# Graph layer: edge messages, degree-scaled sums, node MLP, RMS and layer norm

A Trainium2 kernel in raw Bass, and a series of changes to it. Each change is traced through the code, then its result is given.

Pool gathers source rows, TensorE and ScalarE run the edge network, VectorE forms messages and degrees, and per-tile sums go through a DRAM scratch tensor. Pool then scatters those sums into agg_d and, once per group r, adds the group's tail rows with an accumulating join counted on fin_added. The node phase walks blocks of 2048 rows in four steps each: sync loads x and agg_d rows, TensorE transposes and multiplies them, and the other engines apply the norms and fill the output slots on. Every engine runs its own program, several of them partly in unrolled Fori loops, and only semaphore counts order one engine after another. Ring buffers such as xsc, z and on are reused by step or block number, and the eight PSUM banks are handed over by the same counts.

## The inputs

The reference program's inputs, by name, type and shape:

~~~text
x: float32 [100000, 128]
src: int32 [50000]
dst: int32 [50000]
edge_attr_64: float32 [50000, 64]
L0_gnn_W1n: float32 [128, 128]
L0_gnn_b1n: float32 [128]
L0_gnn_W2n: float32 [128, 128]
L0_gnn_b2n: float32 [128]
L0_gnn_W1e: float32 [64, 128]
L0_gnn_b1e: float32 [128]
L0_gnn_W2e: float32 [128, 128]
L0_gnn_b2e: float32 [128]
L0_gnn_gin_eps: float32 []
L0_gnn_rms_w: float32 [128]
~~~

## The kernel

This version passes the check below. Parts that the changes do not touch are left out, as marked.

~~~python
import concourse.bass as bass
from concourse import mybir
from contextlib import ExitStack
class Count:
    def __init__(self, i, per, base):
        self.i, self.per, self.base = i, per, base
    def __add__(self, k):
        return Count(self.i, self.per, self.base + k)
    def __sub__(self, k):
        return Count(self.i, self.per, self.base - k)
    def __mul__(self, k):
        return Count(self.i, self.per * k, self.base * k)
    def __floordiv__(self, k):
        assert self.per % k == 0
        return Count(self.i, self.per // k, self.base // k)
    def value(self):
        return self.i * self.per + self.base
def build(nc, x, src, dst, edge_attr, W1n, b1n, W2n, b2n, W1e, b1e, W2e, b2e, gin_eps, rms_w, out):
    f32 = mybir.dt.float32
    bf16 = mybir.dt.bfloat16
    f16 = mybir.dt.float16
    i32 = mybir.dt.int32
    ALU = mybir.AluOpType
    ACT = mybir.ActivationFunctionType
    AXIS = mybir.AxisListType
    P = 128
    N, D = x.shape
    E, ED = edge_attr.shape
    RMS_EPS = 1.1920929e-07
    EPS_FLOOR = 1e-12
    LN_EPS = 1e-05
    TB = 4
    W = TB * P
    G, GB = 7, 14
    GT = GB * TB
    BATCHES = G * GB
    T = BATCHES * TB
    PAD = T * P - E
    PAD_P, PAD_K = PAD // GT, PAD % GT
    assert 0 < PAD < GT * P and PAD_K > 0 and PAD_P + 1 <= 16
    NO_NODE = 2 * N
    XS, XF = 40, 8
    SR = 4
    EB, ER = 2, 4
    LB = 4
    DR = 4
    TEMPS = 8
    SKIP = 1000000.0
    BIG = 65536.0
    RB = 4 * TB
    RELOADS = -(-T // RB)
    EARLY = 4
    HIGH = -(-N // P)
    assert HIGH % 2 == 0
    PICK = HIGH // 2
    DIGIT = 2048
    assert E < 65504 and (N + P) * 2 < 2 ** 24
    BN = 16
    ROWS = P * BN
    SPB = BN // TB
    BLOCKS = -(-N // ROWS)
    STEPS = SPB * BLOCKS
    STARTS = [max(N - ROWS * (i + 1), 0) for i in range(BLOCKS)]
    LAST_P = STARTS[-2] // BN
    assert STARTS[-2] % BN == 0 and 96 < LAST_P < P
    XR, AR = 4, 4
    RR, ZR = 4, 16
    OUT_LAG = 6
    OR = 4
    SPLIT = BLOCKS - 4
    LONE, ROUND = 34, SPB * XR
    BOTH = LONE + 3 * ROUND
    SA, SF = BOTH - 7, BOTH - 18
    agg_d = nc.dram_tensor("agg_scratch", (N + P, D), f32)
    agg_rows = agg_d[:, :]
    low_d = nc.dram_tensor("src_low_scratch", (T * P,), f16)
    ends_d = nc.dram_tensor("ends_scratch", (3 * G * P,), f32)
    sums_d = nc.dram_tensor("sums_scratch", (BATCHES * P, TB * D), f32)
    with ExitStack() as ctx:
        def sb(name, shape, dt=f32):
            return ctx.enter_context(nc.sbuf_tensor(name, shape, dt))
        def sem(name):
            return ctx.enter_context(nc.semaphore(name))
        def sems(name, n):
            return [sem(f"{name}{i}") for i in range(n)]
# ... lines 86 to 110 left out
        starts_f = sb("starts_f", [1, BLOCKS])
        waits_f = sb("waits_f", [1, BLOCKS])
        waits_i = sb("waits_i", [1, BLOCKS], i32)
        counting = ctx.enter_context(ExitStack())
        def sb(name, shape, dt=f32):
            return counting.enter_context(nc.sbuf_tensor(name, shape, dt))
# ... lines 117 to 122 left out
        def sb(name, shape, dt=f32):
            return ctx.enter_context(nc.sbuf_tensor(name, shape, dt))
# ... lines 125 to 129 left out
        def sb(name, shape, dt=f32):
            return early.enter_context(nc.sbuf_tensor(name, shape, dt))
# ... lines 132 to 169 left out
        def groups(a):
            return a.rearrange("p (r k) -> p r k", r=G)
# ... lines 172 to 174 left out
        def sb(name, shape, dt=f32):
            return digits.enter_context(nc.sbuf_tensor(name, shape, dt))
# ... lines 177 to 182 left out
        def sb(name, shape, dt=f32):
            return setting.enter_context(nc.sbuf_tensor(name, shape, dt))
# ... lines 185 to 187 left out
        def sb(name, shape, dt=f32):
            return early.enter_context(nc.sbuf_tensor(name, shape, dt))
# ... lines 190 to 196 left out
        def sb(name, shape, dt=f32):
            return persistent.enter_context(nc.sbuf_tensor(name, shape, dt))
# ... lines 199 to 220 left out
        ps = [ctx.enter_context(nc.psum_tensor(f"bank{i}", [P, 512], f32)) for i in range(8)]
# ... lines 222 to 300 left out
        q_ready = sem("q_ready")
        z_ready = sem("z_ready")
        stats_ready = sem("stats_ready")
        parts_ready = sem("parts_ready")
        between_ready = sem("between_ready")
        total_ready = sem("total_ready")
        variance_ready = sem("variance_ready")
        mean_ready = sem("mean_ready")
        spread_ready = sem("spread_ready")
        rstd_ready = sem("rstd_ready")
        offset_ready = sem("offset_ready")
        pe_passed = sem("pe_passed")
        pool_passed = sem("pool_passed")
        on_main = sem("on_main")
        on_act = sem("on_act")
        on_late = sem("on_late")
        block = ctx.enter_context(nc.Block())
        def at(n):
            return n.value() if isinstance(n, Count) else n
        def need(eng, s, value):
            assert not isinstance(value, Count) or value.base > 0
            if not (isinstance(value, int) and value <= 0):
                eng.wait_ge(s, at(value))
        def run(eng, first, rounds, unroll, step):
            with eng.Fori(0, rounds) as i:
                for u in range(first, first + unroll):
                    step(Count(i, unroll, u), u)
            return first + rounds * unroll
        def apart(eng, passed):
            eng.sem_inc(passed, 1)
        def live(n, total):
            return not isinstance(n, int) or 0 <= n < total
        def column(a, t):
            return a[:, bass.ds(at(t), 1)]
        CONSTS = 9
        ZERO_FIRST, ZERO_MORE, ZERO_THEN = 8, 14, 20
        ZERO_AHEAD = len(agg_zeroed)
        ZERO_BLOCKS = N // ROWS
        ZERO_DMAS = ZERO_BLOCKS + 2
        ZERO_REST = (N + P - ZERO_BLOCKS * ROWS) // BN
        assert (N + P - ZERO_BLOCKS * ROWS) % BN == 0 and 112 < ZERO_REST < P
        SRC_REST, DST_LOADS, WEIGHTS = G - 2 + 3, G - 2 + 6, 8
        COUNTS = (0, 1, 6, 7)
        FIN_LAG = 6
        def of_edge(r, p=0, k=0):
            return (G - 1 - r) * GT * P - PAD + p * GT + k
        def runs_of(edges, at_edge, rows, n):
            return bass.AP(edges.tensor, at_edge, [[GT, rows], [1, n]])
        def stores(s, batches):
            return 16 * len(range(s, batches, SR))
        def scatters(q):
            return sum(t % GT < GT - 1 for k in range(q % 2, q, 2) for t in range(k * RB, min((k + 1) * RB, T)))
        def in_group_order(a, i):
            return a[STARTS[i]:STARTS[i] + ROWS, :].rearrange("(p c) d -> p c d", p=P)
        def late(B):
            return isinstance(B, int) and B >= BLOCKS - 2
        def scaled_steps(n, u, lag, near):
            if not isinstance(n, int) or n < STEPS + 4:
                return [(n - lag, u - lag)] if live(n - lag, STEPS) else []
            def reached(i):
                return min(STEPS + 4 - lag + 2 * (i - STEPS - 4), i - near)
            return [(m, m) for m in range(reached(n), min(reached(n + 1), STEPS))]
        def act_tiles(B):
            return (2, 3) if isinstance(B, int) and (SPLIT <= B < BLOCKS - 2 or B == BLOCKS - 1) else (3,)
        def main_tiles(B):
            return (0, 1) if isinstance(B, int) and B >= SPLIT else (0, 1, 2)
        def late_tiles(B):
            return (2,) if B == BLOCKS - 2 else (0, 1)
        MAIN = STEPS - SPB
        def place(m, u):
            B, w = m // SPB, u // SPB
            return B, w % XR, (w + 1) % AR, u % SPB * TB
        def store_step(eng, k):
            B, o, c = BLOCKS - 1, (BLOCKS - 1) % OR, k * TB
            eng.wait_ge(on_late, SPB + k + 1)
            eng.wait_ge(on_act, B * SPB + k + 1)
            rows = out[0:STARTS[-2], :].rearrange("(p c) d -> p c d", c=BN)
            eng.dma_start(rows[0:96, c:c + TB, :], on[0:96, o, c:c + TB, :]).then_inc(out_sent[o], 16)
            eng.dma_start(rows[96:LAST_P, c:c + TB, :], on[96:LAST_P, o, c:c + TB, :]).then_inc(out_sent[o], 16)
        @block.sync
        def _(sp):
# ... lines 382 to 445 left out
            for c in range(4, BATCHES // EB):
                edge_loads(c)
                if c % 2 == 0 and c // 2 * LB < BATCHES:
                    row_loads(c // 2)
            for s in range(SR):
                sp.wait_ge(stored[s], stores(s, (G - 1) * GB))
            sp.dma_start(tails[:, :, :], bass.AP(sums_d, ((GB - 1) * P * TB + TB - 1) * D,
                                                 [[TB * D, P], [GB * P * TB * D, G - 1], [1, D]])).then_inc(tails_in, 16)
            def load_x(i):
                need(sp, z_ready, (i - XR + 1) * SPB)
                sp.dma_start(xn[:, i % XR, :, :], in_group_order(x, i)).then_inc(xn_in[i % XR], 16)
            def load_sums(i):
                joins = sp.value_load(waits_i[0:1, i:i + 1], min_val=16, max_val=16 * G)
                need(sp, cT_done, (i - AR + 1) * SPB)
                sp.wait_ge(fin_added, joins)
                sp.dma_start(ag[:, (i + 1) % AR, :, :], in_group_order(agg_d, i)).then_inc(ag_in[(i + 1) % AR], 16)
            sp.wait_ge(waits_ready, 1)
            sp.wait_ge(msg_ready, XS + XS)
            for k in range(ZERO_AHEAD):
# ... lines 465 to 469 left out
            sp.wait_ge(msg_ready, BATCHES)
            for i in range(BLOCKS + OUT_LAG):
                if 2 <= i < BLOCKS:
                    load_sums(i)
                if XR <= i < BLOCKS:
                    load_x(i)
                C, o = i - OUT_LAG, (i - OUT_LAG) % OR
# ... lines 477 to 479 left out
                elif C >= 0:
                    sp.wait_ge(on_main, (C + 1) * SPB)
                    sp.wait_ge(on_act, (C + 1) * SPB)
                    if late(C):
                        sp.wait_ge(on_late, SPB)
                    sp.dma_start(in_group_order(out, C), on[:, o, :, :]).then_inc(out_sent[o], 16)
            for o in range(OR):
                blocks = len(range(o, BLOCKS, OR))
                sp.wait_ge(out_sent[o], 16 * (blocks + (2 * SPB - 1) * int((BLOCKS - 1) % OR == o)))
        @block.gpsimd
        def _(pool):
# ... lines 491 to 501 left out
            COUNT_LEAD, MIX_LEAD = 16, 3
            def gather(b):
                if b == XS - TEMPS:
                    pool.wait_ge(lists_ready, 1)
                if b < XS - TEMPS:
                    need(pool, counted, min(BATCHES, b * TB - COUNT_LEAD))
                elif b < XS:
                    need(pool, m_done, b - (XS - TEMPS) - MIX_LEAD)
                else:
                    pool.wait_ge(msg_ready, b - XS + 1)
                if b * TB == GT:
                    pool.wait_ge(src_rest, 16 * SRC_REST)
                need(pool, xs_in[b % XF], b // XF * 16 * TB)
                for j in range(TB):
                    t = b * TB + j
                    pool.indirect_dma_start(out=xs[:, b % XS, j, :], out_offset=None, in_=x,
                                            in_offset=bass.IndirectOffsetOnAxis(ap=src_x[:, t:t + 1], axis=0)
                                            ).then_inc(xs_in[b % XF], 16)
            def refill(q):
                batches = min((q + 1) * RB, T) // TB
                for s in range(SR):
                    pool.wait_ge(stored[s], stores(s, batches))
                need(pool, scattered[q % 2], 16 * scatters(q))
                n = batches - q * RB // TB
                pool.dma_start(reload[:, q % 2, 0:n * TB, :].rearrange("p (b j) d -> p b (j d)", j=TB),
                               bass.AP(sums_d, q * P * RB * D, [[TB * D, P], [P * TB * D, n], [1, TB * D]])
                               ).then_inc(reloaded[q % 2], 16)
            def scatter(t):
                q, c = t // RB, t % RB
                if c == 0:
                    pool.wait_ge(reloaded[q % 2], 16 * (q // 2 + 1))
                if t % GT < GT - 1:
                    pool.indirect_dma_start(out=agg_rows,
                                            out_offset=bass.IndirectOffsetOnAxis(ap=sca_i[:, t:t + 1], axis=0),
                                            in_=reload[:, q % 2, c, :], in_offset=None,
                                            bounds_check=N - 1, oob_is_err=False).then_inc(scattered[q % 2], 16)
                if c == RB // 2 and q + 1 < RELOADS:
                    refill(q + 1)
            def join(r):
                q = ((r + 1) * GT - 1) // RB
                for k in (q, q - 1):
                    n = sum(t % GT < GT - 1 for t in range(k * RB, min((k + 1) * RB, (r + 1) * GT)))
                    pool.wait_ge(scattered[k % 2], 16 * (scatters(k) + n))
                pool.wait_ge(fin_scaled, r + 1)
                need(pool, fin_added, 16 * r)
                pool.indirect_dma_start(out=agg_rows, out_offset=bass.IndirectOffsetOnAxis(ap=fin_i[:, r:r + 1], axis=0),
                                        in_=joined[:, r, :], in_offset=None, bounds_check=N + P - 1,
                                        oob_is_err=True, compute_op=ALU.add).then_inc(fin_added, 16)
            for b in range(4):
                gather(b)
            pool.iota(low_i[:, :], pattern=[[P, 2]], base=0, channel_multiplier=1).then_inc(consts, 1)
            pool.iota(fin_no_i[:, :], pattern=[[1, 1]], base=N, channel_multiplier=1).then_inc(consts, 1)
            pool.iota(starts_i[:, :], pattern=[[-ROWS, BLOCKS]], base=N - ROWS, channel_multiplier=0).then_inc(consts, 1)
            pool.memset(ones_b[:, :], 1.0).then_inc(consts, 1)
            pool.memset(step_m[:, :], 0.0).then_inc(step_set, 1)
# ... lines 557 to 560 left out
            for k, (fill, base) in enumerate(((0.5, 0), (-0.5, 1), (0.5, 1 - P))):
                pool.wait_ge(step_set, 3 + k)
                pool.affine_select(out=step_m[:, :], in_=step_m[:, :], compare_op=ALU.not_equal, fill=fill, base=base,
                                   pattern=[[-1, P]], channel_multiplier=1).then_inc(step_set, 1)
            for b in range(4, XS):
                gather(b)
            BEFORE, BESIDE, EARLY_AT = 10, 150, 300
            for b in range(XS, BATCHES):
                gather(b)
                if b == XS:
                    for k in range(ZERO_AHEAD):
                        pool.wait_ge(agg_zeroed[k], 16 * len(range(k, ZERO_DMAS, ZERO_AHEAD)))
                done, parts = max(b - XS - BEFORE, 0), BATCHES - XS - BEFORE
                if b == XS + BEFORE:
                    refill(0)
                for t in range(done * BESIDE // parts, (done + 1) * BESIDE // parts if b >= XS + BEFORE else 0):
                    scatter(t)
            for t in range(BESIDE, T):
                scatter(t)
                for r in range(G - 1):
                    if t == (EARLY_AT + r if r < EARLY else (r + 1) * GT + 30):
                        join(r)
            join(G - 1)
            def node_step(n, u):
                m, w = n - 6, u - 6
                if live(m, STEPS):
                    _, xsl, _, h = place(m, w)
                    pool.wait_ge(rms_ready, at(m + 1))
                    pool.wait_ge(z_ready, at(m - 1))
                    apart(pool, pool_passed)
                    for j in range(TB):
                        last = pool.tensor_scalar(xsc[:, w % 2, j, :], xn[:, xsl, h + j, :], rms[:, w % 4, j:j + 1], 1.0,
                                                  ALU.mult, ALU.mult)
                    last.then_inc(xsc_ready, 1)
                for m, w in scaled_steps(n, u, 18, 15):
                    if not SF <= w < MAIN:
                        continue
                    v, B, o, h = w % ZR, m // SPB, w // SPB % OR, w % SPB * TB
                    if h == 0:
                        pool.wait_ge(mean_ready, at(B + 1))
                        pool.wait_ge(rstd_ready, at(B + 1))
                        pool.wait_ge(out_sent[o], at(B // OR * 16))
                        apart(pool, pool_passed)
                    for j in main_tiles(B):
                        last = pool.tensor_scalar(on[:, o, h + j, :], z[:, v, j, :],
                                                  neg_mean[:, v // SPB, h + j:h + j + 1],
                                                  rstd[:, v // SPB, h + j:h + j + 1], ALU.add, ALU.mult)
                    last.then_inc(on_main, 1)
            node_step(BOTH - 1, BOTH - 1)
            pool.wait_ge(mean_ready, SF // SPB + 1)
            pool.wait_ge(rstd_ready, SF // SPB + 1)
            pool.wait_ge(on_main, SF)
            for n in range(run(pool, BOTH, 7, ROUND, node_step), STEPS + 15):
                node_step(n, n)
        @block.scalar
        def _(act):
            for r in range(1, G - 1):
                act.dma_start(dst_x[:, r, :], runs_of(dst, of_edge(r) - 1, P, GT + 2)).then_inc(dst_in, 16)
            act.wait_ge(dst_padded, 1)
# ... lines 620 to 643 left out
            count_step(1, 1)
            run(act, 2, BATCHES // 2 - 1, 2, count_step)
            act.wait_ge(lengths_ready, 2)
            act.activation(dd[:, :], length[:, :], ACT.Sqrt).then_inc(dd_ready, 1)
            act.activation(fin_dd[:, :], fin_len[:, :], ACT.Sqrt).then_inc(dd_ready, 1)
            def take_inputs(b, u):
                act.wait_ge(eaT_done, at(b + 1))
                need(act, h_done, b - 1)
                act.activation(eaT[:, u % 2, :], ps[2][0:ED, :], ACT.Copy).then_inc(eaT_ready, 1)
            def join_scale(r, bank, k):
                act.activation(joined[:, r, :], bank[:, k * D:(k + 1) * D], ACT.Copy, scale=fin_dd[:, r:r + 1]
                               ).then_inc(fin_scaled, 1)
            def edge_step(b, u):
                if live(b, BATCHES):
                    act.wait_ge(h_done, at(b + 1))
                    need(act, m_done, b - 1)
                    act.activation(he[:, u % 2, :], ps[3][:, :], ACT.Relu, bias=b1e_c[:, 0:1]).then_inc(h_ready, 1)
                m, s = b - 6, (u - 6) % SR
                if live(m, BATCHES):
                    act.wait_ge(scaled_ready, at(m + 1))
                    act.dma_start(sums_d[:, :].rearrange("(b p) c -> b p c", p=P)[bass.ds(at(m), 1), :, :].rearrange(
                        "b p c -> p (b c)"), scaled[:, s, :, :].rearrange("p j d -> p (j d)")).then_inc(stored[s], 16)
                m, s = b - 3, (u - 3) % 2
                if live(m, BATCHES):
                    act.wait_ge(msg_ready, at(m + 1))
                    act.wait_ge(ds_ready, at(m + 1))
                    need(act, summed, (m - 1) * TB)
                    for j in range(TB):
                        last = act.activation(weights[:, s, j, :], msg[:, s, j, :], ACT.Copy, scale=ds[:, s, j:j + 1])
                    last.then_inc(weighed, 1)
                if live(b + 1, BATCHES):
                    take_inputs(b + 1, u + 1)
                m, w = b - 2, u - 2
                if live(m, BATCHES):
                    act.wait_ge(deg_ready, at(m + 1))
                    act.activation(ds[:, w % 2, :], deg[:, w % DR, :], ACT.Sqrt).then_inc(ds_ready, 1)
                m, w = b - 5, u - 5
                if live(m, BATCHES):
                    need(act, stored[w % SR], m // SR * 16)
                    act.wait_ge(summed, at((m + 1) * TB))
                    for j in range(TB):
                        last = act.activation(scaled[:, w % SR, j, :], sums[:, w % 2, j, :], ACT.Copy,
                                              scale=column(dd, m * TB + j))
                    last.then_inc(scaled_ready, 1)
            act.wait_ge(dd_scaled, 1)
            act.wait_ge(wts_in, 16 * WEIGHTS)
            take_inputs(0, 0)
            for b in range(9):
                edge_step(b, b)
            for b in range(run(act, 9, 11, 8, edge_step), BATCHES + 6):
                edge_step(b, b)
                if b == BATCHES:
                    act.wait_ge(fin_summed, EARLY)
                    for r in range(EARLY):
                        join_scale(r, ps[2], r)
                if b == BATCHES + 2:
                    act.wait_ge(fin_summed, G - 1)
                    for r in range(EARLY, G - 1):
                        join_scale(r, ps[3], r - EARLY)
            act.wait_ge(fin_summed, G)
            join_scale(G - 1, ps[7], 0)
            def root_variance(k, c):
                act.wait_ge(variance_ready, at(k + 1))
                need(act, rstd_ready, k - 1)
                act.activation(spread[:, c % 2, :], variance[:, c % 2, :], ACT.Sqrt, bias=ln_eps[:, 0:1],
                               scale=1.0 / D).then_inc(spread_ready, 1)
            def node_step(n, u):
                m, s = n - 6, (u - 6) % 4
                if live(m, STEPS):
                    act.wait_ge(ssq_ready, at(m + 1))
                    need(act, z_ready, m - 3)
                    act.activation(rms[:, s, :], ssq[:, (u - 6) // SPB % 4, s * TB:s * TB + TB], ACT.Sqrt,
                                   bias=rms_eps[:, 0:1], scale=1.0 / D).then_inc(rms_ready, 1)
                m, s = n - 2, (u - 2) % 2
                if live(m, STEPS):
                    act.wait_ge(cT_done, at(m + 1))
                    need(act, hn_done, m - 1)
                    act.activation(cT[:, s, :], ps[s][:, :], ACT.Copy).then_inc(cT_ready, 1)
                m, s = n - 3, (u - 3) % 2
                if live(m, STEPS):
                    act.wait_ge(hn_done, at(m + 1))
                    need(act, o_done, m - 1)
                    act.activation(hn[:, s, :], ps[2 + s][:, :], ACT.Relu, bias=b1n_c[:, 0:1]).then_inc(hn_ready, 1)
                k, c = (n - 16) // SPB, (u - 16) // SPB
                if u % SPB == 0 and live(k, BLOCKS) and not late(k):
                    root_variance(k, c)
                k, c = (n - 14) // SPB, (u - 14) // SPB
                if u % SPB == 2 and late(k) and k < BLOCKS:
                    root_variance(k, c)
                m, w = n - 5, u - 5
                if live(m, STEPS):
                    s = w % 4
                    act.wait_ge(res_ready, at(m + 1))
                    if s == 0:
                        need(act, variance_ready, m // SPB - 3)
                    for j in range(TB):
                        last = act.activation(squares[:, s % 2, j, :], res[:, s, j, :], ACT.Square,
                                              accum_out=ssq[:, w // SPB % 4, s * TB + j:s * TB + j + 1])
                    last.then_inc(ssq_ready, 1)
                for m, w in scaled_steps(n, u, 20, 16):
                    v, B, o, h = w % ZR, m // SPB, w // SPB % OR, w % SPB * TB
                    act.wait_ge(offset_ready, at(B + 1))
                    if h == 0:
                        need(act, out_sent[o], B // OR * 16)
                    for j in act_tiles(B):
                        last = act.activation(on[:, o, h + j, :], z[:, v, j, :], ACT.Identity,
                                              bias=offset[:, v // SPB, h + j:h + j + 1],
                                              scale=rstd[:, v // SPB, h + j:h + j + 1])
                    last.then_inc(on_act, 1)
            for n in range(36):
                node_step(n, n)
            for n in range(run(act, 36, 10, ROUND, node_step), STEPS + 16):
                node_step(n, n)
            for k in range(SPB // 2, SPB):
                store_step(act, k)
        @block.vector
        def _(dve):
            done = [0]
            def link(ins):
                done[0] += 1
                ins.then_inc(dchain, 1)
                dve.wait_ge(dchain, done[0])
            def g3(a):
                return groups(a[:, :])
# ... lines 768 to 797 left out
            dve.tensor_copy(ends[:, 1, :], groups(start)[:, :, GT - 1])
            dve.tensor_reduce(ends[:, 2, :], groups(left), AXIS.X, ALU.max).then_inc(ends_ready, 1)
            link(dve.scalar_tensor_tensor(groups(sca_f), groups(eqn), SKIP, here, ALU.mult, ALU.add))
            dve.tensor_copy(sca_i[:, :], sca_f)
# ... lines 802 to 829 left out
            def pick_column(u, c):
                return dve.tensor_scalar(picks[:, u % 2, c, :], lowq[:, u // LB % 2, u % LB * W:(u % LB + 1) * W],
                                         low_no[:, c:c + 1], None, ALU.is_equal)
# ... lines 833 to 880 left out
            link(dve.scalar_tensor_tensor(eps_abs[:, :], eps1[:, :], -1.0, eps1[:, :], ALU.mult, ALU.max))
            link(dve.tensor_scalar(eps_abs[:, :], eps_abs[:, :], EPS_FLOOR, None, ALU.max))
            link(dve.scalar_tensor_tensor(eps1[:, :], eps_sign[:, :], -1.0, eps_abs[:, :], ALU.add, ALU.mult))
            dve.tensor_scalar(w1n[:, :], w1n[:, :], eps1[:, 0:1], None, ALU.mult)
# ... lines 885 to 890 left out
            dve.tensor_copy(last_f[:, :], last_i[:, :])
            dve.memset(waits_f[:, :], 0.0)
            link(dve.tensor_copy(starts_f[:, :], starts_i[:, :]))
            link(dve.tensor_scalar(starts_f[:, :], starts_f[:, :], 0.0, None, ALU.max))
            for g in range(G):
                link(dve.scalar_tensor_tensor(waits_f[:, :], starts_f[:, :], last_f[:, g:g + 1], waits_f[:, :],
                                              ALU.is_le, ALU.add))
            link(dve.tensor_scalar(waits_f[:, :], waits_f[:, :], 1.0, 16.0, ALU.max, ALU.mult))
            dve.tensor_copy(waits_i[:, :], waits_f[:, :]).then_inc(waits_ready, 1)
            dve.wait_ge(src_cols, 2)
            def degree(b, u, j):
                if j == 0:
                    dve.wait_ge(first_counted, at(b + 1))
                    need(dve, ds_ready, b - DR + 1)
                if j == TB // 2:
                    dve.wait_ge(second_counted, at(b + 1))
                return dve.scalar_tensor_tensor(picked[:, j, :], iota_h[:, 0:PICK], column(src_hi, b * TB + j),
                                                ps[COUNTS[j]][:, 0:PICK], ALU.is_equal, ALU.mult,
                                                accum_out=deg[:, u % DR, j:j + 1])
            def floor_degrees(b, u):
                dve.wait_ge(deg_picked, at(b + 1))
                dve.tensor_scalar(deg[:, u % DR, :], deg[:, u % DR, :], 1.0, None, ALU.max).then_inc(deg_floored, 1)
            def invert_degrees(b, u):
                dve.wait_ge(deg_floored, at(b + 1))
                dve.reciprocal(deg[:, u % DR, :], deg[:, u % DR, :]).then_inc(deg_ready, 1)
# ... lines 916 to 930 left out
            def edge_step(b, u, slot):
                picking, found, mixed, adding = live(b + 1, BATCHES), live(b - 1, BATCHES), live(b - 2, BATCHES), u >= 4
                if picking:
                    dve.wait_ge(lowq_in[(u + 1) // LB % 2], at(((b + 1) // (2 * LB) + 1) * 16))
                    need(dve, second_counted, b)
                for c in range(3 + TB):
                    if picking and c < 2:
                        picked_column = pick_column(u + 1, c)
                        if c == 1:
                            picked_column.then_inc(picks_ready, 1)
                    if found:
                        if c == 0:
                            degree(b - 1, u - 1, 2)
                        if c == 1:
                            degree(b - 1, u - 1, 3).then_inc(deg_picked, 1)
                        if c == 2:
                            floor_degrees(b - 1, u - 1)
                        if c == 3:
                            invert_degrees(b - 1, u - 1)
                    if live(b, BATCHES):
                        if c == 4:
                            degree(b, u, 0)
                        if c == 5:
                            degree(b, u, 1).then_inc(first_picked, 1)
                    if adding and 2 <= c < 2 + TB:
                        sum_tile(b - 4, u - 4, c - 2)
                    if mixed and c == 2 + TB:
                        messages(b - 2, u - 2, slot)
# ... lines 959 to 995 left out
            def chain(n, u, lag, phase, of_late, operation):
                k = (n - lag) // SPB
                if u % SPB == phase and live(k, BLOCKS) and late(k) == of_late:
                    operation(k, (u - lag) // SPB)
            def finish(m, w, tiles, finished):
                v, B, o, h = w % ZR, m // SPB, w // SPB % OR, w % SPB * TB
                if h == 0:
                    dve.wait_ge(rstd_ready, at(B + 1))
                    dve.wait_ge(mean_ready, at(B + 1))
                    need(dve, out_sent[o], B // OR * 16)
                for j in tiles:
                    last = dve.tensor_scalar(on[:, o, h + j, :], z[:, v, j, :], neg_mean[:, v // SPB, h + j:h + j + 1],
                                             rstd[:, v // SPB, h + j:h + j + 1], ALU.add, ALU.mult)
                last.then_inc(finished, 1)
            def node_step(n, u):
# ... lines 1011 to 1021 left out
                k, c = (n - 12) // SPB, (u - 12) // SPB % 2
                if u % SPB == 0 and live(k, BLOCKS):
                    dve.wait_ge(stats_ready, at((k + 1) * SPB))
                    dve.tensor_tensor(apart2[:, c, :], stats[:, c, :, 1], stats[:, c, :, 4], ALU.subtract)
                    dve.tensor_tensor(within[:, c, :], stats[:, c, :, 2], stats[:, c, :, 5], ALU.add)
                    dve.tensor_tensor(mean2[:, c, :], stats[:, c, :, 1], stats[:, c, :, 4], ALU.add
                                      ).then_inc(parts_ready, 1)
                m, s = n - 7, (u - 7) % RR
                if live(m, STEPS):
                    dve.wait_ge(res_ready, at(m + 1))
                    if both:
                        dve.wait_ge(z_ready, at(m))
                    q = ps[7][:, :] if both else xsc[:, s % 2, :, :].rearrange("p j d -> p (j d)")
                    dve.tensor_tensor(q, res[:, s, :, :].rearrange("p j d -> p (j d)"), ps[6][:, :],
                                      ALU.mult).then_inc(q_ready, 1)
                m, v = n - 8, (u - 8) % ZR
                if live(m, STEPS):
                    dve.wait_ge(z_ready, at(m + 1))
                    for j in range(TB):
                        last = dve.bn_stats(stats[:, (v // SPB) % 2, (v % SPB) * TB + j, :], z[:, v, j, :])
# ... lines 1042 to 1045 left out
                k, c = (n - 17) // SPB, (u - 17) // SPB
                if u % SPB == 1 and live(k, BLOCKS) and not late(k):
                    invert_spread(k, c)
                    if isinstance(k, int) and k == BLOCKS - 3:
                        set_offset(k, c)
                k, c = (n - 18) // SPB, (u - 18) // SPB
# ... lines 1052 to 1057 left out
                if live(m, STEPS):
                    _, xsl, _, h = place(m, w)
                    dve.wait_ge(q_ready, at(m + 1))
                    need(dve, on_act, m - ZR + 1)
                    if both:
                        need(dve, on_main, m - ZR + 1)
                        dve.wait_ge(xsc_ready, at(m - SA + 1))
                        dve.tensor_tensor(z[:, v, :, :].rearrange("p j d -> p (j d)"), ps[7][:, :],
                                          xsc[:, w % 2, :, :].rearrange("p j d -> p (j d)"), ALU.add).then_inc(z_ready, 1)
                    else:
                        dve.wait_ge(rms_ready, at(m + 1))
                        for j in range(TB):
                            last = dve.scalar_tensor_tensor(z[:, v, j, :], xn[:, xsl, h + j, :], rms[:, s, j:j + 1],
                                                            xsc[:, w % 2, j, :], ALU.mult, ALU.add)
                        last.then_inc(z_ready, 1)
                chain(n, u, 12, 0, True, sum_parts)
                if live(n - 18, STEPS) and not both:
                    finish(n - 18, u - 18, (0, 1, 2), on_main)
                m = n - 16
                if isinstance(n, int) and (BLOCKS - 2) * SPB <= m < STEPS:
                    finish(m, m, late_tiles(m // SPB), on_late)
            for n in range(LONE):
                node_step(n, n)
            run(dve, LONE, (BOTH - LONE) // ROUND, ROUND, node_step)
            for n in range(run(dve, BOTH, 7, ROUND, node_step), STEPS + 16):
                node_step(n, n)
        @block.tensor
        def _(pe):
            pe.wait_ge(ident_s, 1)
            pe.wait_ge(src_cols, 1)
            for j in range(TB):
# ... lines 1089 to 1115 left out
            def pick_counts(b, u, half):
                pe.wait_ge(picks_ready, at(b + 1))
                need(pe, deg_picked if half else first_picked, b)
                for j in range(TB // 2):
                    tile = half * TB // 2 + j
                    for c in range(2):
                        for d in range(2):
                            last = pe.matmul(ps[COUNTS[tile]][:, 0:PICK], picks[:, u % 2, c, tile * P:(tile + 1) * P],
                                             table[:, c, d, :], start=c == 0 and d == 0, stop=c == 1 and d == 1)
                last.then_inc(second_counted if half else first_counted, 1)
            def turn_inputs(b, u):
                c = u // EB
                pe.wait_ge(ea_in[c % ER], at((b // (EB * ER) + 1) * 16))
                apart(pe, pe_passed)
                for j in range(TB):
                    last = pe.transpose(ps[2][0:ED, j * P:(j + 1) * P], ea[:, c % ER, u % EB * TB + j, :], ident[:, :])
                last.then_inc(eaT_done, 1)
            def join_tails(r, bank, k, of):
                pe.matmul(bank[:, k * D:(k + 1) * D], same[:, r, :], of, start=True, stop=True).then_inc(fin_summed, 1)
            def edge_step(b, u):
                s, r = u % 2, (u - 1) % 2
                if live(b, BATCHES):
                    pe.wait_ge(eaT_ready, at(b + 1))
                    need(pe, h_ready, b)
                    pe.matmul(ps[3][:, :], w1e[:, :], eaT[:, s, :], start=True, stop=True).then_inc(h_done, 1)
                if live(b + 1, BATCHES):
                    turn_inputs(b + 1, u + 1)
                if live(b, BATCHES):
                    pick_counts(b, u, 0)
                if u >= 1:
                    need(pe, msg_ready, b - 2)
                    pe.matmul(ps[4 + r][:, :], ones_b[:, :], bias[:, 0, :, :].rearrange("p j d -> p (j d)"),
                              start=True, stop=False)
                    pe.wait_ge(h_ready, at(b))
                    for j in range(TB):
                        last = pe.matmul(ps[4 + r][:, j * P:(j + 1) * P], he[:, r, j * P:(j + 1) * P], w2e[:, :],
                                         start=False, stop=j == TB - 1)
                    last.then_inc(m_done, 1)
                if live(b, BATCHES):
                    pick_counts(b, u, 1)
# ... lines 1156 to 1158 left out
            for b in range(8):
                edge_step(b, b)
            for b in range(run(pe, 8, 11, 8, edge_step), BATCHES + 1):
                edge_step(b, b)
                if b == BATCHES - 1:
                    pe.wait_ge(tails_in, 16)
                    for r in range(EARLY):
                        join_tails(r, ps[2], r, tails[:, r, :])
            for r in range(EARLY, G - 1):
                join_tails(r, ps[3], r - EARLY, tails[:, r, :])
            pe.wait_ge(summed, T)
            join_tails(G - 1, ps[7], 0, sums[:, (BATCHES - 1) % 2, TB - 1, :])
            def node_step(n, u):
                m, s = n - 4, (u - 4) % 2
                if live(m, STEPS):
                    need(pe, res_ready, m - 1)
                    pe.matmul(ps[4 + s][:, :], ones_b[:, :], bias[:, 1, :, :].rearrange("p j d -> p (j d)"),
                              start=True, stop=False)
                    pe.wait_ge(hn_ready, at(m + 1))
                    for j in range(TB):
                        last = pe.matmul(ps[4 + s][:, j * P:(j + 1) * P], hn[:, s, j * P:(j + 1) * P], w2n[:, :],
                                         start=False, stop=j == TB - 1)
                    last.then_inc(o_done, 1)
                m, s = n - 1, (u - 1) % 2
                if live(m, STEPS):
                    B, xsl, asl, h = place(m, u - 1)
                    pe.wait_ge(xn_in[xsl], at((B // XR + 1) * 16))
                    need(pe, cT_ready, m - 1)
                    for j in range(TB):
                        pe.matmul(ps[s][:, j * P:(j + 1) * P], xn[:, xsl, h + j, :], ident[:, :], is_transpose=True,
                                  start=j == 0, stop=False)
                    pe.wait_ge(ag_in[asl], at((B // AR + 1) * 16))
                    for j in range(TB):
                        last = pe.matmul(ps[s][:, j * P:(j + 1) * P], ag[:, asl, h + j, :], ident[:, :],
                                         is_transpose=True, start=False, stop=j == TB - 1)
                    last.then_inc(cT_done, 1)
                m, s = n - 2, (u - 2) % 2
                if live(m, STEPS):
                    if isinstance(m, int) and m < 2:
                        pe.wait_ge(fin_scaled, G)
                    pe.wait_ge(cT_ready, at(m + 1))
                    need(pe, hn_ready, m - 1)
                    pe.matmul(ps[2 + s][:, :], w1n[:, :], cT[:, s, :], start=True, stop=True).then_inc(hn_done, 1)
# ... lines 1202 to 1205 left out
_INS = ['x', 'src', 'dst', 'edge_attr_64', 'L0_gnn_W1n', 'L0_gnn_b1n', 'L0_gnn_W2n', 'L0_gnn_b2n', 'L0_gnn_W1e',
        'L0_gnn_b1e', 'L0_gnn_W2e', 'L0_gnn_b2e', 'L0_gnn_gin_eps', 'L0_gnn_rms_w']
def kernel(**inputs):
# ... lines 1209 to 1214 left out
    for name in _INS:
# ... lines 1216 to 1218 left out
        args.append(nc.dram_tensor(f"in_{name}", a.shape, _mybir.dt.from_np(a.dtype), kind="ExternalInput").ap())
    out = nc.dram_tensor("out_0", arrays["in_x"].shape, _mybir.dt.float32, kind="ExternalOutput").ap()
# ... lines 1221 to 1224 left out
~~~

## The check

Each version is built for the chip and then run in the instruction-level simulator with its race detector on. The run must end, and the outputs must be finite and agree with the reference within bounds. A version can fail by a data race (a PSUM bank conflict among them), a semaphore race, a deadlock, NaN or inf, wrong values, a read of memory that it has not written, or a refusal by the build. The simulator fills memory that was never written with NaN and refuses most reads of bytes that still belong to an earlier tile.

## Change 1, to the kernel above

This one passes the check and is taken as given; a later change starts from it.

~~~diff
--- before.py
+++ after.py
@@ -455,7 +455,7 @@
                 need(sp, z_ready, (i - XR + 1) * SPB)
                 sp.dma_start(xn[:, i % XR, :, :], in_group_order(x, i)).then_inc(xn_in[i % XR], 16)
             def load_sums(i):
-                joins = sp.value_load(waits_i[0:1, i:i + 1], min_val=16, max_val=16 * G)
+                joins = sp.value_load(waits_i[0:1, i:i + 1], min_val=1, max_val=16 * G)
                 need(sp, cT_done, (i - AR + 1) * SPB)
                 sp.wait_ge(fin_added, joins)
                 sp.dma_start(ag[:, (i + 1) % AR, :, :], in_group_order(agg_d, i)).then_inc(ag_in[(i + 1) % AR], 16)
~~~

## Change 2, to the kernel above

This one passes the check and is taken as given; a later change starts from it.

~~~diff
--- before.py
+++ after.py
@@ -895,7 +895,7 @@
             for g in range(G):
                 link(dve.scalar_tensor_tensor(waits_f[:, :], starts_f[:, :], last_f[:, g:g + 1], waits_f[:, :],
                                               ALU.is_le, ALU.add))
-            link(dve.tensor_scalar(waits_f[:, :], waits_f[:, :], 1.0, 16.0, ALU.max, ALU.mult))
+            link(dve.tensor_scalar(waits_f[:, :], waits_f[:, :], 16.0, 1.0, ALU.mult, ALU.max))
             dve.tensor_copy(waits_i[:, :], waits_f[:, :]).then_inc(waits_ready, 1)
             dve.wait_ge(src_cols, 2)
             def degree(b, u, j):
~~~

## Change 3, to the kernel above

~~~diff
--- before.py
+++ after.py
@@ -587,7 +587,6 @@
                     _, xsl, _, h = place(m, w)
                     pool.wait_ge(rms_ready, at(m + 1))
                     pool.wait_ge(z_ready, at(m - 1))
-                    apart(pool, pool_passed)
                     for j in range(TB):
                         last = pool.tensor_scalar(xsc[:, w % 2, j, :], xn[:, xsl, h + j, :], rms[:, w % 4, j:j + 1], 1.0,
                                                   ALU.mult, ALU.mult)
@@ -600,7 +599,6 @@
                         pool.wait_ge(mean_ready, at(B + 1))
                         pool.wait_ge(rstd_ready, at(B + 1))
                         pool.wait_ge(out_sent[o], at(B // OR * 16))
-                        apart(pool, pool_passed)
                     for j in main_tiles(B):
                         last = pool.tensor_scalar(on[:, o, h + j, :], z[:, v, j, :],
                                                   neg_mean[:, v // SPB, h + j:h + j + 1],
~~~

The change removes both apart(pool, pool_passed) calls, which stood between the waits and the tensor_scalar instructions in the gpsimd node_step. Two things are to be checked: whether the waits on mean_ready, rstd_ready and out_sent[o] build and hold the first write of on without an instruction after them, and whether those on rms_ready and z_ready do so for the first write of xsc.

`finish` on the vector engine has register-valued waits on rstd_ready, mean_ready and out_sent[o] in a row before its `tensor_scalar`, and Pool's own join has up to four waits before `indirect_dma_start`. Runs of waits with no instruction between them are thus a form the build takes. In Pool's program the three waits still precede the first write of on. Slot o served B // OR earlier blocks, each with a store counting 16, so `B // OR * 16` means all of them have left the slot.

For xsc, `rms_ready` at m + 1 covers the rms column of step m. `z_ready` at m - 1 covers z steps 0 to m - 2, and step m - 2 is the last reader of slot m % 2. Both waits stand before the first multiply.

No line shown waits on pool_passed, and the removed sem_inc gave no completion: the Trainium skill's PSUM page counts semaphore operations as sequencer instructions, which wait only until earlier instructions are dispatched. The readers of these writes wait on xsc_ready and on_main, which `last.then_inc` still raises.

Verdict: it passes the check.

Result: the version passed the check.

## Change 4, on top of change 1

~~~diff
--- before.py
+++ after.py
@@ -309,8 +309,6 @@
         spread_ready = sem("spread_ready")
         rstd_ready = sem("rstd_ready")
         offset_ready = sem("offset_ready")
-        pe_passed = sem("pe_passed")
-        pool_passed = sem("pool_passed")
         on_main = sem("on_main")
         on_act = sem("on_act")
         on_late = sem("on_late")
@@ -326,8 +324,6 @@
                 for u in range(first, first + unroll):
                     step(Count(i, unroll, u), u)
             return first + rounds * unroll
-        def apart(eng, passed):
-            eng.sem_inc(passed, 1)
         def live(n, total):
             return not isinstance(n, int) or 0 <= n < total
         def column(a, t):
@@ -578,7 +574,7 @@
             for t in range(BESIDE, T):
                 scatter(t)
                 for r in range(G - 1):
-                    if t == (EARLY_AT + r if r < EARLY else (r + 1) * GT + 30):
+                    if t == (EARLY_AT + r if r < EARLY else (r + 1) * GT + 20):
                         join(r)
             join(G - 1)
             def node_step(n, u):
@@ -587,7 +583,6 @@
                     _, xsl, _, h = place(m, w)
                     pool.wait_ge(rms_ready, at(m + 1))
                     pool.wait_ge(z_ready, at(m - 1))
-                    apart(pool, pool_passed)
                     for j in range(TB):
                         last = pool.tensor_scalar(xsc[:, w % 2, j, :], xn[:, xsl, h + j, :], rms[:, w % 4, j:j + 1], 1.0,
                                                   ALU.mult, ALU.mult)
@@ -600,7 +595,6 @@
                         pool.wait_ge(mean_ready, at(B + 1))
                         pool.wait_ge(rstd_ready, at(B + 1))
                         pool.wait_ge(out_sent[o], at(B // OR * 16))
-                        apart(pool, pool_passed)
                     for j in main_tiles(B):
                         last = pool.tensor_scalar(on[:, o, h + j, :], z[:, v, j, :],
                                                   neg_mean[:, v // SPB, h + j:h + j + 1],
@@ -651,6 +645,7 @@
                 need(act, h_done, b - 1)
                 act.activation(eaT[:, u % 2, :], ps[2][0:ED, :], ACT.Copy).then_inc(eaT_ready, 1)
             def join_scale(r, bank, k):
+                act.wait_ge(fin_summed, r + 1)
                 act.activation(joined[:, r, :], bank[:, k * D:(k + 1) * D], ACT.Copy, scale=fin_dd[:, r:r + 1]
                                ).then_inc(fin_scaled, 1)
             def edge_step(b, u):
@@ -693,15 +688,12 @@
             for b in range(run(act, 9, 11, 8, edge_step), BATCHES + 6):
                 edge_step(b, b)
                 if b == BATCHES:
-                    act.wait_ge(fin_summed, EARLY)
                     for r in range(EARLY):
                         join_scale(r, ps[2], r)
                 if b == BATCHES + 2:
-                    act.wait_ge(fin_summed, G - 1)
                     for r in range(EARLY, G - 1):
                         join_scale(r, ps[3], r - EARLY)
-            act.wait_ge(fin_summed, G)
-            join_scale(G - 1, ps[7], 0)
+            join_scale(G - 1, ps[3], G - 1 - EARLY)
             def root_variance(k, c):
                 act.wait_ge(variance_ready, at(k + 1))
                 need(act, rstd_ready, k - 1)
@@ -895,7 +887,7 @@
             for g in range(G):
                 link(dve.scalar_tensor_tensor(waits_f[:, :], starts_f[:, :], last_f[:, g:g + 1], waits_f[:, :],
                                               ALU.is_le, ALU.add))
-            link(dve.tensor_scalar(waits_f[:, :], waits_f[:, :], 1.0, 16.0, ALU.max, ALU.mult))
+            link(dve.tensor_scalar(waits_f[:, :], waits_f[:, :], 16.0, 1.0, ALU.mult, ALU.max))
             dve.tensor_copy(waits_i[:, :], waits_f[:, :]).then_inc(waits_ready, 1)
             dve.wait_ge(src_cols, 2)
             def degree(b, u, j):
@@ -1029,8 +1021,6 @@
                 m, s = n - 7, (u - 7) % RR
                 if live(m, STEPS):
                     dve.wait_ge(res_ready, at(m + 1))
-                    if both:
-                        dve.wait_ge(z_ready, at(m))
                     q = ps[7][:, :] if both else xsc[:, s % 2, :, :].rearrange("p j d -> p (j d)")
                     dve.tensor_tensor(q, res[:, s, :, :].rearrange("p j d -> p (j d)"), ps[6][:, :],
                                       ALU.mult).then_inc(q_ready, 1)
@@ -1126,7 +1116,6 @@
             def turn_inputs(b, u):
                 c = u // EB
                 pe.wait_ge(ea_in[c % ER], at((b // (EB * ER) + 1) * 16))
-                apart(pe, pe_passed)
                 for j in range(TB):
                     last = pe.transpose(ps[2][0:ED, j * P:(j + 1) * P], ea[:, c % ER, u % EB * TB + j, :], ident[:, :])
                 last.then_inc(eaT_done, 1)
@@ -1167,7 +1156,7 @@
             for r in range(EARLY, G - 1):
                 join_tails(r, ps[3], r - EARLY, tails[:, r, :])
             pe.wait_ge(summed, T)
-            join_tails(G - 1, ps[7], 0, sums[:, (BATCHES - 1) % 2, TB - 1, :])
+            join_tails(G - 1, ps[3], G - 1 - EARLY, sums[:, (BATCHES - 1) % 2, TB - 1, :])
             def node_step(n, u):
                 m, s = n - 4, (u - 4) % 2
                 if live(m, STEPS):
~~~

The change drops apart and its semaphores, moves later joins to offset 20, gives join_scale its own wait, moves the last tail sum to ps[3], reorders the waits_f arithmetic and drops a z_ready wait. Two things are to be checked: whether every join that need(pool, fin_added, 16 * r) counts is issued before join(r), and whether each ps[7] product is written only after the previous z step has read it.

With GT = 56, `(r + 1) * GT + 20` gives 300 for r = 4, the same t as `EARLY_AT + r` for r = 0. Pool issues join(0) there and enters join(4), which needs fin_added at 64 while joins 1 to 3 stand behind it at t = 301 to 303; only 16 arrives. At ps[7], the dropped z_ready wait held step m's product until z of step m - 1 had read the bank; both are vector-engine instructions, so program order is what remains there. The join order is a fault, yet another is met first.

`join_tails` writes r = 0 to 3 into ps[2], and each product adds one to fin_summed. `join_scale(0, ps[2], 0)` now waits only for `fin_summed` at 1, so nothing orders its read after products 1 to 3. Their columns are disjoint, but the Trainium skill's PSUM page forbids two engines on one bank and quadrant at once, and both span 128 partitions.

join(0) itself waits for the fin_scaled that this activation raises, so join(4) comes later. The node phase waits for fin_scaled at G, so the z steps come later still. The race is on bank 2.

Verdict: it fails with a data race.

Result: the version failed with a data race.

~~~text
PsumBankConflict: PSUM bank conflict (core 0): Activation READ(bank2) and the earlier PE WRITE(bank2) both use PSUM bank 2, partitions 0-31, and nothing orders them: the earlier instruction is PE instruction #3338 and engine Activation is only synchronized with PE instructions through #3335. Two engines may not access one 2048-byte PSUM bank within the same 32-partition quadrant at the same time, reads included and whether or not their bytes overlap (here partitions 0-127 on PE and 0-127 on Activation): the bank is one single-ported RAM per partition and the hardware does not arbitrate. On trn2 the NEFF runs to completion and NRT reports TRAINIUM_NC_ERROR_TYPE_PSUM_COLLISION (NRT_EXEC_COMPLETED_WITH_ERR, code 1004), a colliding read can return corrupted data and a colliding Activation or DVE write is mostly dropped; measured for every pairing of a PE write, an Activation read or write and a DVE read or write in one block, clean across quadrants and across banks. Order the two with a semaphore wait, or put them on different banks. (neuron-cc's scheduler fences such pairs, in a pass concourse does not run; Tile serializes the accesses to each PSUM bank.)
[cut]
~~~

## Change 5, on top of change 2

~~~diff
--- before.py
+++ after.py
@@ -455,7 +455,7 @@
                 need(sp, z_ready, (i - XR + 1) * SPB)
                 sp.dma_start(xn[:, i % XR, :, :], in_group_order(x, i)).then_inc(xn_in[i % XR], 16)
             def load_sums(i):
-                joins = sp.value_load(waits_i[0:1, i:i + 1], min_val=16, max_val=16 * G)
+                joins = sp.value_load(waits_i[0:1, i:i + 1], min_val=1, max_val=16 * G)
                 need(sp, cT_done, (i - AR + 1) * SPB)
                 sp.wait_ge(fin_added, joins)
                 sp.dma_start(ag[:, (i + 1) % AR, :, :], in_group_order(agg_d, i)).then_inc(ag_in[(i + 1) % AR], 16)
~~~

The change lowers the min_val of the value_load in load_sums from 16 to 1, on a kernel whose waits_f is multiplied by 16 before the maximum with 1. Two things are to be checked: whether every waits_i entry that load_sums reads lies between 1 and 16 * G, and whether waiting for that count on fin_added orders each agg_d load after every join into its rows.

In the version it starts from, a waits_f column counts the groups whose last_f reaches the block's starts_f: a whole number c from 0 to 7. Multiplying by 16.0 gives 0, 16, 32 and so on to 112, and the maximum with 1.0 changes only the 0. The copy into waits_i is exact for such numbers, and sync waits for waits_ready. The possible entries are 1 and the multiples of 16 up to 112, so the bounds 1 and 16 * G admit them all.

Pool reaches the joins in rising r, at t = 300 to 303, 310, 366 and after the loop. `need(pool, fin_added, 16 * r)` lets join(r) start only when r joins have counted in full, so 16c on fin_added means joins 0 to c - 1 have landed. Seven joins supply 112, which satisfies the largest entry.

`sp.wait_ge(fin_added, joins)` uses the loaded number, which the new bound does not alter. Where c is 0, no group reaches the block's rows, so its wait of 1 has no join to cover.

Verdict: it passes the check.

Result: the version passed the check.
